# A change to a kernel

A Trainium2 kernel in raw Bass. Each change is traced through the code before it is run; then its result is given, and at the end why.

## The inputs

From the reference program:

~~~python
kernel_name = 'mk_xattn_seq_d1_seqx_r4_59fe81'
~~~

The reference program's inputs, by name, type and shape:

~~~text
x: float32 [2, 1024, 256]
ctx_1024: float32 [2, 77, 256]
L0_xattn_Wq_s: float32 [16, 256, 16]
L0_xattn_bq_s: float32 [16, 16]
L0_xattn_Wk_s: float32 [16, 256, 16]
L0_xattn_bk_s: float32 [16, 16]
L0_xattn_Wv_s: float32 [16, 256, 16]
L0_xattn_bv_s: float32 [16, 16]
L0_xattn_W1: float32 [256, 256]
L0_xattn_b1: float32 [256]
L0_xattn_g1: float32 [256]
L0_xattn_be1: float32 [256]
L0_xattn_Wq_c: float32 [16, 256, 16]
L0_xattn_bq_c: float32 [16, 16]
L0_xattn_Wk_c: float32 [16, 256, 16]
L0_xattn_bk_c: float32 [16, 16]
L0_xattn_Wv_c: float32 [16, 256, 16]
L0_xattn_bv_c: float32 [16, 16]
L0_xattn_W2: float32 [256, 256]
L0_xattn_b2: float32 [256]
L0_xattn_g2: float32 [256]
L0_xattn_be2: float32 [256]
L0_xattn_g3: float32 [256]
L0_xattn_be3: float32 [256]
L0_xattn_Wf1: float32 [256, 1024]
L0_xattn_bf1: float32 [1024]
L0_xattn_Wf2: float32 [1024, 256]
L0_xattn_bf2: float32 [256]
~~~

## The kernel

This version passes the check below. Parts that the changes do not touch are left out, as marked.

~~~python
from contextlib import ExitStack
import concourse.bass as bass
from concourse import mybir
ALU = mybir.AluOpType
ACT = mybir.ActivationFunctionType
AX = mybir.AxisListType
F32 = mybir.dt.float32
F32R = mybir.dt.float32r
BF16 = mybir.dt.bfloat16
P = 128
B, T, C, H, D = 2, 1024, 256, 16, 16
S_CTX = 77
FF = 4 * C
EPS = 1e-5
HI, LO = 0, 1
PASSES = [(HI, HI), (HI, LO), (LO, HI)]
KC = C // P
CHUNK = 512
CT = CHUNK // P
NCH = B * T // CHUNK
TILES = T // P
GH = 4
NG = B * H // GH
GW = GH * D
PARTS = 3
QP = [0, 0, 0, 1, 1, 2]
KP = [0, 1, 2, 0, 1, 0]
ROWS = D * len(QP)
Q_RUNS = [(0, 0, 3), (3, 1, 2), (5, 2, 1)]
K_RUNS = [(0, 0, 3), (3, 0, 2), (5, 0, 1)]
ROWS_S = ROWS + PARTS
SCALE = float(D) ** 0.5
NEG = -1e30
BANK = 512
M_BANKS = 3
S_BANKS = 3
P_SLOTS = 3
BQ_S, BK_S, BQ_C, BK_C, G1, BE1, G2, BE2, G3, BE3, BF1 = 0, 2, 4, 6, 8, 10, 12, 14, 16, 18, 20
NCOLS = 20 + FF // P
BV_S, B1, BV_C, B2, BF2 = range(5)
W1, WQ_C, W2 = 0, C, 2 * C
class Attention:
    def __init__(self, causal, keys, slots, before):
        self.causal, self.keys, self.slots = causal, keys, slots
        self.nb = len(slots)
# ... lines 46 to 83 left out
        self.before = before
    def first_unit(self, ui):
        return sum(u[0] < ui for u in self.units)
    def unit_width(self, u):
        ui, _, k = self.units[u]
        return min(BANK, self.steps[ui][1] - k * BANK)
    def units_to(self, g, ui=0):
        return self.unit0 + g * len(self.units) + self.first_unit(ui)
    def pieces_to(self, g, n=0):
        return self.piece0 + g * self.n_pieces + n
    def step_end(self, g, u):
        ui = self.units[u][0]
        return ui if u + 1 == len(self.units) or self.units[u + 1][0] != ui else None
    def probs_slot(self, g, ui):
        return (self.n_steps * g + ui + (not self.causal)) % P_SLOTS
    def slot_free(self, g, ui):
        step = self.n_steps * g + ui - P_SLOTS
        if step >= 0:
            return self.pieces_to(step // self.n_steps, sum(p[0] <= step % self.n_steps for p in self.pieces))
        if not self.before:
            return 0
        b = self.before
        last = max(n for n in range(NG * b.n_steps) if n % P_SLOTS == self.probs_slot(g, ui))
        return b.pieces_to(last // b.n_steps, sum(p[0] <= last % b.n_steps for p in b.pieces))
    def spread(self, costs):
        total, at, out = sum(costs), 0.0, []
        for c in costs:
            out.append(at / total)
            at += c
        return out
# ... lines 114 to 127 left out
SELF = Attention(True, T, slots=(0, 1, 2), before=None)
CROSS = Attention(False, S_CTX, slots=(2, 0, 3, 1, 4), before=SELF)
HALVED = (4, 5)
BANK_DONE = 3
USES = ("chunk", "shift", "rows", "turn", "qproj")
SELF_US, CROSS_US = 26.0, 6.5
END = NG * SELF_US
SELF_EARLY = [14, 18, 22, 26, 30, 36, 44]
def order():
# ... lines 137 to 145 left out
    def add(t, *what):
        events.append((t, 3, what))
    add(END + 2.0, "product", SELF, NG - 1, SELF.n_pieces - 1)
    for g in range(NG - 1):
        after = starts[g + 1]
# ... lines 151 to 157 left out
    for half, copied, inverted, divided in ((0, -4.5, -1.6, 7.5), (1, 2.4, 8.3, 14.6)):
# ... lines 159 to 168 left out
            add(END + 36.4 if g == 3 else nxt + 0.45 * CROSS_US, "product", CROSS, g, 1)
    copied = {(3, 0): END + 36.0, (3, 1): END + 37.5}
    packed = {1: END + 21.8, 2: END + 32.5, 3: END + 41.82}
    for g in range(NG - 1):
        nxt = crossed[g] + CROSS_US
        for n in range(2):
            add(copied.get((g, n), nxt + (0.46 + 0.5 * n) * CROSS_US), "copy", CROSS, g, n)
        if g < NG - 2:
            add(packed.get(g, nxt + 1.1 * CROSS_US), "packed", CROSS, g, None)
    for g, inverted, spread, divided in ((1, 24.6, 47.0, 57.0), (3, 50.0, 50.2, 60.0)):
        add(END + inverted, "inverted", CROSS, g, None)
        add(END + inverted + 0.1, "stored", CROSS, g, None)
        add(END + spread, "spread", CROSS, g, None)
        add(END + divided, "divided", CROSS, g, None)
    add(crossed[-1] + CROSS_US, "stored", CROSS, NG - 3, None)
    add(crossed[-1] + CROSS_US, "spread", CROSS, NG - 3, None)
    add(crossed[-1] + CROSS_US - 0.2, "inverted", CROSS, NG - 3, None)
    for n, t in enumerate([5.2 * SELF_US, 5.8 * SELF_US, END + 8.5, END + 15.6]):
        for half in range(2):
# ... lines 188 to 190 left out
        for kc in range(KC):
            add(t + 0.4 * kc, "turn", SELF, n, kc)
        for hh in range(2):
            add(t + (3.0 if n < 2 else 2.5) + 1.0 * hh, "qproj", SELF, n, hh)
            add(t + (5.0 if n < 2 else 4.5) + 1.0 * hh, "second", SELF, n, hh)
    for n, t in enumerate([END + 31.0, END + 31.1, END + 52.1, END + 58.2]):
        add(t, "bias", SELF, n)
    for g, t in enumerate([7.1 * SELF_US, 7.15 * SELF_US, 7.2 * SELF_US, END + 4.0]):
        add(t, "load", CROSS, g, None)
    for g, half, t in ((4, 0, 25.0), (5, 0, 25.1), (4, 1, 31.0), (5, 1, 31.1), (6, None, 41.9), (7, None, 46.9)):
        add(END + t, "load", CROSS, g, half)
    w2 = END + 62.0
    for n in range(2):
        for half in range(2):
            add(w2 + 3.0 * n + 1.5 * half, "rows", CROSS, n, half)
        add(w2 + 8.0 + 3.0 * n, "norm", CROSS, n)
    add(END + 40.0, "weights", SELF, 0)
    add(END + 45.6, "weights", SELF, 1)
    add(END + 63.0, "raw", SELF, 0)
# ... lines 210 to 213 left out
    for what in stream:
        if what[0] in USES:
# ... lines 216 to 220 left out
STREAM, RING = order()
USE_AT = {what: i for i, what in enumerate(RING)}
def dve_uses(use):
    return sum(what[0] != "turn" for what in RING[:use + 1])
ACT_NORMS = [0, 1, 2, 3, 2 * NCH + 1]
def at_least(eng, sem, value):
    if not isinstance(value, int) or value > 0:
        eng.wait_ge(sem, value)
def build(nc, x, w_qkv, w_ctx, w_mid, w_f1, w_f2, ctx_t, cols, rows, out):
    x_d = x.rearrange("b t c -> (b t) c").rearrange("(n p) c -> p n c", p=P)
    out_d = out.rearrange("b t c -> (b t) c").rearrange("(n p) c -> p n c", p=P)
    q_dram = nc.dram_tensor("q_parts", (PARTS, NG, GW, T), BF16).ap()
    k_dram = nc.dram_tensor("k_parts", (PARTS, NG, GW, T), BF16).ap()
    qc_dram = nc.dram_tensor("qc_parts", (PARTS, NG, GW, T), BF16).ap()
    recip_dram = nc.dram_tensor("recip_rows", (2, NG // 2, 2 * GH, T), F32).ap()
    qh_dram = nc.dram_tensor("qc_half_parts", (PARTS, 2, 2, GW, CHUNK), BF16).ap()
    kc_dram = nc.dram_tensor("kc_parts", (PARTS, NG, GW, S_CTX), BF16).ap()
    with ExitStack() as ctx:
        def sb(name, shape, dt=F32):
            return ctx.enter_context(nc.sbuf_tensor(name, shape, dt))
        def sem(name):
            return ctx.enter_context(nc.semaphore(name))
# ... lines 243 to 252 left out
        recips = sb("recips", [P, T])
# ... lines 254 to 259 left out
        with ExitStack() as self_only:
            arena_v = self_only.enter_context(nc.sbuf_tensor("arena_v", [P, NG * TILES * GW], F32))
# ... lines 262 to 267 left out
        with ExitStack() as between:
            xn_mid = between.enter_context(nc.sbuf_tensor("xn_mid", [P, 2, KC, CHUNK], F32))
# ... lines 270 to 286 left out
        with ExitStack() as attention_only:
            stacks = attention_only.enter_context(nc.sbuf_tensor("stacks", [ROWS_S, 6, GH, T], BF16))
            arena_p = attention_only.enter_context(nc.sbuf_tensor("arena_p", [P, P_SLOTS * GH * T], F32))
        q_stack = stacks[:, 0:5, :, :]
        q_cross = q_stack.rearrange("p n h t -> p n (h t)").rearrange("p n (s h t) -> p n s h t", s=2, h=GH)
        k_self = stacks[:, 3:6, :, :]
# ... lines 293 to 301 left out
        def scratch(*shape):
            n = 1
            for s in shape:
                n *= s
            a = arena_p[:, at[0]:at[0] + n]
            at[0] += n
            names = "abcd"[:len(shape)]
            if len(shape) == 1:
                return a
            return a.rearrange("p (" + " ".join(names) + ") -> p " + " ".join(names),
                               **{k: s for k, s in zip(names, shape)})
# ... lines 313 to 316 left out
        def normed_t(k, kc):
            return xn_mid[:, k % 2, kc, :] if NCH <= k < 2 * NCH else xn_t[:, k % 2, kc, :]
        ps = ctx.enter_context(nc.psum_tensor("ps", [P, 8, 512], F32))
        acc = ps[:, 6:8, :].rearrange("p b (j c) -> p (b j) c", c=C)
        out_region = ps[:, 6:8, :].rearrange("p b n -> p (b n)")
        def m_bank(use):
            return ps[:, S_BANKS + use % M_BANKS, :]
# ... lines 324 to 337 left out
        parts_out = [sem(f"parts_out{s}") for s in range(4)]
# ... lines 339 to 360 left out
        S1, S2 = Sems("self", SELF), Sems("cross", CROSS)
        of = {SELF: S1, CROSS: S2}
        scores, exps, pv = sem("scores"), sem("exps"), sem("pv")
# ... lines 364 to 371 left out
        U_KC, U_QC, U_H = 4 * NCH, 4 * NCH + 2, 4 * NCH + 2 + 2 * NCH
        def split_unit(u):
# ... lines 374 to 390 left out
            return CHUNK, c0 + hh, [(a.rearrange("p g r t -> (g r) p t"), 0, CHUNK)]
        def parts_landed(u):
            return 16 * sum(2 if U_KC <= v < U_QC else 1 for v in range(u % 4, u + 1, 4))
        def rest_of(u, width):
            return (rest_mid if u >= U_QC else rest)[:, u % 4, 0:width]
        def qproj_use(u):
            return USE_AT["qproj", SELF, (u - U_QC) // 2, u % 2]
        def split_from(u, width):
            return m_bank(qproj_use(u))[:, 0:width] if u >= U_QC else ps[:, unit_bank(u), 0:width]
        def unit_bank(u):
            if u < U_KC:
                return (2, 6, 7, 2)[u % 4]
            return (2, 6)[u % 2]
        def self_left(eng):
            eng.wait_ge(S1.recips_stored, 16 * (NG // 2))
            eng.wait_ge(S1.late_stored, 16)
        def pack_sums(eng, a, s, g, half=None):
            eng.wait_ge(s.out_copied, a.n_copies * (g + 1) + (half or 0))
            at_least(eng, s.recips_stored, 16 * (g // 2))
            if a.before and g < 2:
# ... lines 411 to 419 left out
            eng.dma_start(sums[r0:r0 + GW, :],
                          out_t[1::2 * D, g % 2, :].rearrange("h (s c) -> h s c", c=sums.shape[1]))\
                .then_inc(s.sums_in[g % 2], 16)
        def pack_heads(eng, a, s, g, half=None):
            eng.wait_ge(s.out_copied, a.n_copies * (g + 1) + (half or 0))
            r0 = GW * (g % 2)
            lo, hi = (0, T) if half is None else (half * CHUNK, (half + 1) * CHUNK)
            eng.dma_start(heads_out[r0:r0 + GW, g // 2, lo:hi],
                          out_t[0::2, g % 2, lo:hi])\
                .then_inc(s.late_heads if half else s.heads_in[g % 2], 16)
        block = ctx.enter_context(nc.Block())
        @block.sync
        def _(sp):
            sp.dma_start(xs[:, 0:CT, :], x_d[:, 0:CT, :]).then_inc(x_in[0], 16)
            sp.dma_start(col[:, :], cols).then_inc(col_in, 16)
            sp.dma_start(wqkv[:, :, :], w_qkv.rearrange("(k p) n -> p k n", p=P)).then_inc(wqkv_in, 16)
            for n in range(1, NCH):
                sp.dma_start(xs[:, n * CT:(n + 1) * CT, :], x_d[:, n * CT:(n + 1) * CT, :]).then_inc(x_in[n], 16)
                if n == 1:
                    sp.dma_start(row[:, :, :], rows.rearrange("(o r) c -> o r c", o=1).to_broadcast([P, 5, C]))\
# ... lines 440 to 443 left out
            def store_parts(u):
                width, _, dsts = split_unit(u)
                sp.wait_ge(split_p, u + 1)
                for dst, c0, w in dsts:
                    sp.dma_start(dst, parts[:, u % 4, :, c0:c0 + w]).then_inc(parts_out[u % 4], 16)
            def load_blocks(src, dst, which, gs, arrived, lo=0, hi=None, blks=range(len(QP))):
                for blk in blks:
                    r0, n = next((b * D + blk - b, n) for b, _, n in Q_RUNS if b <= blk < b + n)
                    sp.dma_start(dst[r0:r0 + (D - 1) * n + 1:n, :, lo:hi],
                                 src[which[blk], gs, :, lo:hi].rearrange("g (d h) t -> d g h t", d=D))\
                        .then_inc(arrived, 16)
            def load_half(half):
                lo, hi = half * CHUNK, (half + 1) * CHUNK
                arrived = S1.q_in[0] if half else half_in
                for slot in range(2):
                    sp.wait_ge(parts_out[slot], parts_landed(4 * half + slot))
                load_blocks(q_dram, q_stack[:, 0, :, :], QP, slice(0, 1), arrived, lo, hi)
                load_blocks(k_dram, k_self[:, 0, :, :], KP, slice(0, 1), arrived, lo, hi)
            def load_run(src, dst, g, arrived, blk, part, n, same):
                rows_of = src[part:part + (1 if same else n), g, :, :].rearrange("p (d h) t -> d p (h t)", d=D)
                sp.dma_start(dst[blk * D:(blk + n) * D, :, :].rearrange("p h t -> p (h t)"),
                             rows_of.to_broadcast([D, n, GH * T]) if same else rows_of).then_inc(arrived, 16)
            def load_half_stack(g, half, arrived, blk, part, n, same):
                rows_of = qh_dram[part:part + (1 if same else n), half, g - HALVED[0], :, :]
                rows_of = rows_of.rearrange("p (d h) t -> d p (h t)", d=D)
                to = q_cross[blk * D:(blk + n) * D, CROSS.slots[g % CROSS.nb], half, :, :].rearrange("p h t -> p (h t)")
                sp.dma_start(to, rows_of.to_broadcast([D, n, GH * CHUNK]) if same else rows_of).then_inc(arrived, 16)
            def load_stacks(a, g, runs=range(2 * len(Q_RUNS)), half=None):
                s, slot = of[a], a.slots[g % a.nb]
                if a.causal:
                    if g >= a.nb:
                        sp.wait_ge(scores, SELF.units_to(g - a.nb + 1))
                elif g < a.nb:
                    held = max(n for n in range(NG) if n % SELF.nb == slot % SELF.nb)
                    sp.wait_ge(scores, SELF.units_to(held + 1))
                else:
                    sp.wait_ge(scores, CROSS.units_to(g - a.nb + 1))
                for n in runs:
                    if half is not None:
                        load_half_stack(g, half, s.q_in[g % a.nb] if half else q_half[g % 2], *Q_RUNS[n], True)
                    elif n < len(Q_RUNS):
                        load_run(q_dram if a.causal else qc_dram, q_stack[0:ROWS, slot, :, :], g, s.q_in[g % a.nb],
                                 *Q_RUNS[n], True)
                    elif a.causal:
                        load_run(k_dram, k_self[0:ROWS, slot, :, :], g, s.q_in[g % a.nb],
                                 *K_RUNS[n - len(Q_RUNS)], False)
            def load_shift(a, g, use):
                sp.wait_ge(use_read, dve_uses(use))
                for k in range(PARTS):
                    n = GH * TILES
                    dst = q_stack[ROWS + k:ROWS + k + 1, a.slots[g % a.nb], :, :]
                    sp.dma_start(dst.rearrange("o h (i t) -> o (h i) t", t=P), shift_t[k * n:(k + 1) * n, :])\
                        .then_inc(of[a].shift_in[g % a.nb], 16)
            def store_recips(a, g, half=None):
                s = of[a]
                sp.wait_ge(s.recips_done, g // 2 + 1 + (half or 0))
                dst = recip_dram[0 if a.causal else 1, g // 2]
                if half is None:
                    sp.dma_start(dst.rearrange("h (s c) -> (h s) c", c=sums.shape[1]), sums[:, :])\
                        .then_inc(s.recips_stored, 16)
                else:
                    sp.dma_start(dst[:, half * CHUNK:(half + 1) * CHUNK]
                                 .rearrange("h (s c) -> h s c", c=sums_half.shape[2]), sums_half[:, half, :])\
                        .then_inc(s.late_stored if half else s.recips_stored, 16)
            def spread_recips(a, g, half=None):
                s = of[a]
                lo, hi = (0, T) if half is None else (half * CHUNK, (half + 1) * CHUNK)
                src = recip_dram[0 if a.causal else 1, g // 2][:, lo:hi]
                if half:
                    sp.wait_ge(s.late_stored, 16)
                else:
                    sp.wait_ge(s.recips_stored, 16 * (g // 2 + 1))
                at_least(sp, s.heads_done, g // 2)
                if a.before and g < 2:
                    sp.wait_ge(of[a.before].heads_done, NG // 2 + 1)
                sp.dma_start(recips[:, lo:hi],
                             src.rearrange("h (o t) -> h o t", o=1).to_broadcast([2 * GH, D, hi - lo]))\
                    .then_inc(s.late_recips if half else s.recips_in, 16)
            def self_loads(g, u):
                if g == NG - 1 and SELF.step_end(g, u) == 1:
                    sp.wait_ge(S1.v_set, NG)
                    sp.dma_start(wf1, w_f1.rearrange("(k p) n -> p k n", p=P)).then_inc(ff_in, 16)
                if g and u < 2 * len(Q_RUNS):
                    if g - 1 + SELF.nb < NG:
                        load_stacks(SELF, g - 1 + SELF.nb, [u])
                    if g == NG - 2:
                        sp.wait_ge(scores, SELF.units_to(NG - 2))
                        load_blocks(kc_dram, k_ctx.rearrange("p g h t -> p (g h) t"), KP, slice(0, NG), S2.k_in,
                                    blks=[u])
            def attention():
                for op, a, *what in STREAM:
                    if op == "use" and what[1][0] == "shift":
                        load_shift(a, what[1][2], what[0])
                    elif op == "packed":
                        pack_sums(sp, a, of[a], *what)
                        pack_heads(sp, a, of[a], *what)
                    elif op == "stored":
                        store_recips(a, *what)
                    elif op == "spread":
                        spread_recips(a, *what)
                    elif op == "score" and a.causal:
                        self_loads(*what)
                    elif op == "second":
                        store_parts(U_QC + 2 * what[0] + what[1])
                    elif op == "load":
                        g, half = what
                        for n in range(2) if half is None else [half]:
                            u = U_QC + 2 * (2 * (g // (NG // B)) + n) + g % (NG // B) // 2
                            sp.wait_ge(parts_out[u % 4], parts_landed(u))
                        load_stacks(a, g, range(len(Q_RUNS)), half)
                    elif op == "raw":
                        sp.wait_ge(split_p, U_H)
                        sp.wait_ge(ff_in, 16)
                        sp.dma_start(wf2, w_f2.rearrange("(k p) n -> p k n", p=P)).then_inc(ff_in, 16)
                pack_sums(sp, CROSS, S2, NG - 2)
                pack_heads(sp, CROSS, S2, NG - 2)
                pack_heads(sp, CROSS, S2, NG - 1)
                store_recips(CROSS, NG - 1)
                spread_recips(CROSS, NG - 1)
            def wait_parts(units):
                for slot in range(4):
                    sp.wait_ge(parts_out[slot], parts_landed(max(u for u in range(units) if u % 4 == slot)))
            for u in range(U_QC):
                if u in (NCH, 2 * NCH):
                    load_half(u // NCH - 1)
                if u == 3 * NCH:
                    wait_parts(2 * NCH)
                    load_stacks(SELF, 1)
                store_parts(u)
            load_stacks(SELF, 2)
            wait_parts(U_QC)
            attention()
            for n in range(NCH):
# ... lines 577 to 582 left out
        def _(pool):
            c = [0]
            def made(ins, n=1):
                ins.then_inc(consts, 1)
                c[0] += 1
# ... lines 588 to 612 left out
            def add_bias(k):
                n = k % NCH
                r = (B1, B2, BF2)[k // NCH]
                pool.wait_ge(ln_done, CT * (k + 1))
                if k == 0:
                    pool.wait_ge(row_in, 16)
                for j in range(CT):
                    xt = xs[:, n * CT + j, :]
                    ins = pool.tensor_tensor(xt, xt, row[:, r, :], ALU.add)
                ins.then_inc(bias_added, 1)
            def third_parts(*units):
                for u in units:
                    width, _, _ = split_unit(u)
                    p = parts[:, u % 4, :, 0:width]
                    pool.wait_ge(split_b, u + 1)
                    pool.tensor_tensor(p[:, 2, :], rest_of(u, width), p[:, 1, :], ALU.subtract)\
                        .then_inc(split_p, 1)
            def weight_halves(high, low, w, done):
                pool.tensor_copy(high, w).then_inc(done, 1)
                pool.wait_ge(done, 1)
                pool.tensor_tensor(low, w, high, ALU.subtract).then_inc(done, 1)
            def set_v(g):
                pool.wait_ge(acc_read, 2 * a_at["v", 1 + 2 * (g // (NG // B))] + 2)
                if g > 1:
                    pool.wait_ge(pv, SELF.pieces_to(g - 1))
                pool.tensor_copy(v_group[:, g % 2, :, :, 0::2],
                                 v_self[:, g, :, :].rearrange("p i (h d) -> p i h d", d=D)).then_inc(S1.v_set, 1)
            def set_v_ctx():
                pool.wait_ge(acc_read, 2 * a_at["vc", 0] + 2)
                pool.wait_ge(pv, SELF.pieces_to(NG - 1))
                pool.wait_ge(S1.masked, SELF.kt * (NG - 1) + 1)
                pool.memset(v_group[64:P, 0, :, :, :], 0.0).then_inc(S2.v_set, 1)
                pool.wait_ge(S2.v_set, 1)
                pool.memset(v_group[0:S_CTX, 0, :, :, 1::2], 1.0).then_inc(S2.v_set, 1)
                pool.tensor_copy(v_group[0:S_CTX, 0, :, :, 0::2],
                                 v_ctx[:, :, :].rearrange("p g (h d) -> p g h d", d=D)).then_inc(S2.v_set, 1)
            def split_shift(a, g):
                n = a.group0 + g
# ... lines 651 to 665 left out
            def mask(g, ui):
                pool.wait_ge(exps, SELF.units_to(g, ui + 1))
                for i, q0, w, off in SELF.steps[ui][0]:
                    blk = probs[:, SELF.probs_slot(g, ui), :, off:off + P]
                    pool.affine_select(out=blk, in_=blk, compare_op=ALU.is_ge, fill=0.0, base=0,
                                       pattern=[[0, GH], [1, P]], channel_multiplier=-1).then_inc(S1.masked, 1)
# ... lines 672 to 696 left out
            def low_half(k):
                for kc in range(KC):
                    pool.wait_ge(tp_read, 2 * k + kc + 1)
                    pool.tensor_tensor(xn_r[:, LO, k % 2, kc, :], xn_t[:, k % 2, kc, :], xn_r[:, HI, k % 2, kc, :],
                                       ALU.subtract).then_inc(xn_low_a, 1)
# ... lines 702 to 720 left out
            pool.wait_ge(acc_full, 2 * a_at["v", NCH - 1] + 2)
            pool.wait_ge(split_p, U_QC)
            made(pool.memset(probs[64:P, 2, :, SELF.steps[2][1]:T], 0.0))
            pool.wait_ge(consts, 10)
# ... lines 725 to 735 left out
        def _(act):
            def copy_half(k, kc, bank):
                p = k % 2
                gcol, bcol = ((G1, BE1), (G2, BE2), (G3, BE3))[k // NCH]
                act.wait_ge(tp_full, 2 * k + kc + 1)
                if kc == 0 and 2 <= k < NCH:
                    act.wait_ge(acc_full, 2 * a_at["v", k - 2] + 2)
                if kc == 0 and NCH + 2 <= k < 2 * NCH:
                    act.wait_ge(use_full, dve_uses(USE_AT["qproj", SELF, k - NCH - 2, 1]))
                if kc == 0 and 2 * NCH + 2 <= k:
                    act.wait_ge(ring_full, U_QC + 8 * (k - 2 * NCH - 2) + 8)
                    act.wait_ge(xn_low, KC * (k - 2 * NCH - 1))
                if kc == 0 and 2 <= k < NCH:
                    act.wait_ge(xn_low_a, KC * (k - 1))
                if k >= 2 * NCH or k < NCH:
                    nc.scalar.activation(xn_r[:, HI, p, kc, :], bank, ACT.Identity,
                                         scale=col[:, gcol + kc:gcol + kc + 1],
                                         bias=col[:, bcol + kc:bcol + kc + 1]).then_inc(xn_full, 1)
                nc.scalar.activation(normed_t(k, kc), bank, ACT.Identity,
                                     scale=col[:, gcol + kc:gcol + kc + 1],
                                     bias=col[:, bcol + kc:bcol + kc + 1]).then_inc(tp_read, 1)
            def copy_norm(k):
                for kc in range(KC):
                    copy_half(k, kc, ps[:, kc, :])
            def first_part(u):
                width, c, _ = split_unit(u)
                if u < U_QC:
                    act.wait_ge(ring_full, u + 1)
                else:
                    act.wait_ge(use_full, dve_uses(qproj_use(u)))
                if u >= 4:
                    act.wait_ge(parts_out[u % 4], parts_landed(u - 4))
                nc.scalar.activation(parts[:, u % 4, 0, 0:width], split_from(u, width), ACT.Identity,
                                     bias=col[:, c:c + 1]).then_inc(split_a, 1)
            def second_part(u):
                width, _, _ = split_unit(u)
                if u < U_QC:
                    act.wait_ge(split_v, u + 1)
                else:
                    act.wait_ge(use_read, dve_uses(qproj_use(u)))
                nc.scalar.activation(parts[:, u % 4, 1, 0:width], rest_of(u, width), ACT.Copy)\
                    .then_inc(split_b, 1)
            def split(units):
                first_part(units[0])
                for u, after in zip(units, units[1:]):
                    first_part(after)
                    second_part(u)
                second_part(units[-1])
            def exp(a, g, u):
                ui, h, k = a.units[u]
                unit, width = a.units_to(g) + u, a.unit_width(u)
                if u == 0 or a.units[u - 1][0] != ui:
                    at_least(act, pv, a.slot_free(g, ui))
                act.wait_ge(scores, unit + 1)
                nc.scalar.activation(probs[0:a.kp, a.probs_slot(g, ui), h, k * BANK:k * BANK + width],
                                     ps[0:a.kp, unit % S_BANKS, 0:width], ACT.Exp, scale=SCALE).then_inc(exps, 1)
            def copy_out(a, g, n):
                s = of[a]
                halves = a.n_copies if g < NG - 1 else 2
                act.wait_ge(pv, a.pieces_to(g, BANK_DONE + 1 if a.causal and halves == 2 and n == 0
                                            else (n + 1) * a.n_pieces // halves))
                if n == 0:
                    at_least(act, s.sums_in[g % 2], 16 * (g // 2))
                    at_least(act, s.heads_in[g % 2], 16 * (g // 2))
                    if a.before and g < 2:
                        act.wait_ge(S1.sums_in[g], 16 * (NG // 2 + 1 - g))
                        act.wait_ge(S1.heads_in[g], 16 * (NG // 2))
                        if g:
                            act.wait_ge(S1.late_sums, 16)
                            act.wait_ge(S1.late_heads, 16)
                w = T // halves
                nc.scalar.activation(out_t[:, g % 2, n * w:(n + 1) * w], out_region[:, n * w:(n + 1) * w],
                                     ACT.Copy).then_inc(s.out_copied, 1)
            def attention():
                for op, a, *what in STREAM:
                    if op == "score":
                        exp(a, *what)
                    elif op == "copy":
                        copy_out(a, *what)
                    elif op == "use" and what[1][0] == "turn":
                        copy_half(NCH + what[1][2], what[1][3], m_bank(what[0]))
                    elif op == "use" and what[1][0] == "qproj":
                        first_part(U_QC + 2 * what[1][2] + what[1][3])
                    elif op == "second":
                        second_part(U_QC + 2 * what[0] + what[1])
                copy_norm(2 * NCH)
                for n in range(CROSS.n_copies):
                    copy_out(CROSS, NG - 1, n)
                pack_sums(act, CROSS, S2, NG - 1)
            def apply_norm(k):
                p = k % 2
                act.wait_ge(ln_rstd, k + 1)
                if k >= 2:
                    act.wait_ge(tp_full, 2 * (k - 2) + 2)
                for j in range(CT):
                    nc.scalar.activation(xn[:, p, j, :], xs[:, k % NCH * CT + j, :], ACT.Identity,
                                         scale=rstd[:, p, j:j + 1], bias=neg_mean[:, p, j:j + 1]).then_inc(ln_done, 1)
# ... lines 833 to 844 left out
            split(range(4 * (NCH - 1), U_QC))
            act.wait_ge(split_p, U_QC)
            act.wait_ge(acc_full, 2 * a_at["vc", 0] + 2)
            act.wait_ge(tp_full, 2 * NCH)
            attention()
            apply_norm(2 * NCH + 1)
            def hidden(n):
                if n:
                    act.wait_ge(acc_full, 2 * a_at["f", n - 1] + 2)
                for f in range(FF // P):
                    u = U_H + n * (FF // P) + f
                    act.wait_ge(ring_full, u + 1 - 2 * NCH)
                    nc.scalar.activation(hid_r[:, HI, f, :], ps[:, 2 + u % 4, :], ACT.Relu,
                                         bias=col[:, BF1 + f:BF1 + f + 1]).then_inc(hid_full, 1)
                    at_least(act, hid_low, u - U_H - 1)
                    nc.scalar.activation(full[:, u % 2, :], ps[:, 2 + u % 4, :], ACT.Relu,
                                         bias=col[:, BF1 + f:BF1 + f + 1]).then_inc(hid_done, 1)
# ... lines 862 to 866 left out
        def _(pe):
            def turn_norm(k):
                i, p = k, k % 2
                pe.wait_ge(ln_done, CT * (k + 1))
                for kc in range(KC):
                    at_least(pe, tp_read, 2 * (i - 1) + kc + 1)
                    for j in range(CT):
                        ins = nc.tensor.transpose(ps[:, kc, j * P:(j + 1) * P], xn[:, p, j, kc * P:(kc + 1) * P],
                                                  identf[:, :])
                    ins.then_inc(tp_full, 1)
# ... lines 877 to 890 left out
            def project(u, k, weights, rhs, width, n_terms=KC):
                ring_free(u)
                for t in range(n_terms):
                    ins = nc.tensor.matmul(ps[:, unit_bank(u), 0:width], weights(t), rhs(t),
                                           start=(t == 0), stop=(t == n_terms - 1))
                ins.then_inc(ring_full, 1)
            def rows_product(key, lhs_t, rhs, n_k):
                i = a_at[key]
                for half in range(2):
                    at_least(pe, acc_read, 2 * (i - 1) + half + 1)
                    if key[0] == "v":
                        pe.wait_ge(split_v, 4 * key[1] + 2 + half)
                    for j in (2 * half, 2 * half + 1):
                        for k in range(n_k):
                            ins = nc.tensor.matmul(acc[:, j, :], lhs_t(k, j), rhs(k), start=(k == 0),
                                                   stop=(k == n_k - 1))
                    ins.then_inc(acc_full, 1)
# ... lines 908 to 923 left out
            def context():
# ... lines 925 to 929 left out
                pe.wait_ge(acc_read, 2 * i)
                pe.wait_ge(split_v, U_QC)
                for b in range(B):
                    for kc in range(KC):
# ... lines 934 to 936 left out
            def k_rows(a, n, g, h, lo):
                at = (g * GH + h) * S_CTX
                return k_self[0:n, a.slots[g % a.nb], h, lo:lo + P] if a.causal else k_ctx_row[0:n, at:at + P]
            def q_columns(a, g, n, h, lo, hi):
                slot = a.slots[g % a.nb]
                if a.causal or g not in HALVED:
                    return q_stack[0:n, slot, h, lo:hi]
                t0 = lo // CHUNK * CHUNK
                return q_cross[0:n, slot, lo // CHUNK, h, lo - t0:hi - t0]
            def chunk(use, a, g, c):
# ... lines 947 to 950 left out
                elif c == (a.late_chunk if g == 0 else 0):
# ... lines 952 to 954 left out
                    if not a.causal and g in HALVED:
                        pe.wait_ge(q_half[g % 2], 16 * len(Q_RUNS))
                    else:
                        pe.wait_ge(s.q_in[g % a.nb], 16 * n_loads)
                    if g == 0 and not a.causal:
                        pe.wait_ge(s.k_in, 16 * len(KP))
                elif not a.causal and g in HALVED and t == CT:
                    pe.wait_ge(s.q_in[g % a.nb], 16 * len(Q_RUNS) * (g // a.nb + 1))
                diagonal = a.causal and s0 + w == (t + 1) * P
                slot = a.slots[g % a.nb]
# ... lines 965 to 973 left out
            def shift_rows(use, a, g):
                pe.wait_ge(shift_step, 5 * (a.group0 + g + 1))
                dst = m_bank(use).bitcast(BF16)[0:PARTS * GH * TILES, 0:P]
                return nc.tensor.transpose(dst, shift[:, :, :].rearrange("p a b -> p (a b)"), identb[:, :])
            def rows(use, a, n, half):
                b, t0 = n // 2, n % 2 * CHUNK + 2 * half * P
                pe.wait_ge(of[a].heads_done, KC * (b + 1) + (a.causal and n == 3))
                if a.causal and n == 0:
                    pe.wait_ge(mid_in, 16)
                w0 = W1 if a.causal else W2
                for j in range(2):
                    for kc in range(KC):
                        ins = nc.tensor.matmul(m_bank(use)[:, j * C:(j + 1) * C],
                                               heads_out[:, KC * b + kc, t0 + j * P:t0 + (j + 1) * P],
                                               wmid[:, kc, w0:w0 + C], start=(kc == 0), stop=(kc == KC - 1))
                return ins
            def turn(use, n, kc):
                pe.wait_ge(ln_done, CT * (NCH + n + 1))
                for j in range(CT):
                    ins = nc.tensor.transpose(m_bank(use)[:, j * P:(j + 1) * P],
                                              xn[:, n % 2, j, kc * P:(kc + 1) * P], identf[:, :])
                return ins
            def qproj(use, n, hh):
                pe.wait_ge(tp_read, 2 * (NCH + n) + 2)
                for kc in range(KC):
                    ins = nc.tensor.matmul(m_bank(use), wmid[:, kc, WQ_C + hh * P:WQ_C + (hh + 1) * P],
                                           normed_t(NCH + n, kc), start=(kc == 0), stop=(kc == KC - 1))
                return ins
            def score(a, g, u):
                ui, h, k = a.units[u]
                unit = a.units_to(g) + u
                if u == 0:
                    pe.wait_ge(of[a].shift_in[g % a.nb], 16 * PARTS * (g // a.nb + 1))
                at_least(pe, exps, unit - S_BANKS + 1)
                for i, q0, w, off in a.steps[ui][0]:
                    lo, hi = max(off, k * BANK), min(off + w, (k + 1) * BANK)
                    if lo < hi:
                        ins = nc.tensor.matmul(ps[:, unit % S_BANKS, lo - k * BANK:hi - k * BANK],
# ... lines 1012 to 1014 left out
                                               start=True, stop=True)
                ins.then_inc(scores, 1)
            def product(a, g, n):
                ui, parts_of = a.pieces[n]
# ... lines 1019 to 1024 left out
                else:
                    pe.wait_ge(exps, a.units_to(g) + GH * (n + 1))
                    pe.wait_ge(s.v_set, 3)
                    if g:
                        pe.wait_ge(s.out_copied, a.n_copies * (g - 1) + n + 1)
                    else:
                        pe.wait_ge(of[a.before].out_copied, NG * a.before.n_copies + 1)
                slot = a.probs_slot(g, ui)
                for m, bank in parts_of:
# ... lines 1034 to 1043 left out
            def bank_free(use):
                if use < M_BANKS:
                    return
                held = RING[use - M_BANKS]
                if held[0] == "turn":
                    pe.wait_ge(tp_read, 2 * (NCH + held[2]) + held[3] + 1)
                else:
                    pe.wait_ge(use_read, dve_uses(use - M_BANKS))
            def attention(lo, hi=None):
                for op, a, *what in STREAM[lo:hi]:
                    if op == "score":
# ... lines 1055 to 1079 left out
            attention(SELF_EARLY[5], SELF_EARLY[6])
            pe.wait_ge(split_v, U_QC)
            pe.wait_ge(acc_read, 2 * a_at["vc", 0] + 2)
            pe.wait_ge(consts, 9)
            attention(SELF_EARLY[6], -1)
            pe.wait_ge(exps, CROSS.units_to(NG))
            def heads_product(k, s, w0):
                b, t0 = k % NCH // 2, k % 2 * CHUNK
                pe.wait_ge(s.heads_done, KC * (b + 1))
                rows_product(("w", k), lambda kc, j: heads_out[:, KC * b + kc, t0 + j * P:t0 + (j + 1) * P],
                             lambda kc: wmid[:, kc, w0:w0 + C], KC)
# ... lines 1091 to 1094 left out
            def feed_out(n):
                pe.wait_ge(hid_low, (FF // P) * (n + 1))
                if n == 0:
                    pe.wait_ge(wf2_halves, 2)
                    pe.wait_ge(S2.out_copied, CROSS.n_copies * NG)
                terms = [(k, hw, hx) for k in range(FF // P) for hx, hw in PASSES]
                rows_product(("f", n), lambda t, j: hid_r[:, terms[t][2], terms[t][0], j * P:(j + 1) * P],
                             lambda t: wf2r[:, terms[t][1], terms[t][0], :], len(terms))
            def hidden(n):
                k = 2 * NCH + n
                pe.wait_ge(xn_low, KC * (n + 1))
                for f in range(FF // P):
                    u = U_H + n * (FF // P) + f
                    ring_free(u)
                    terms = [(kc, hw, hx) for kc in range(KC) for hw, hx in PASSES]
                    for i, (kc, hw, hx) in enumerate(terms):
                        ins = nc.tensor.matmul(ps[:, 2 + u % 4, :], wf1r[hw][:, kc, f * P:(f + 1) * P],
                                               xn_r[:, hx, k % 2, kc, :], start=(i == 0),
                                               stop=(i == len(terms) - 1))
                    ins.then_inc(ring_full, 1)
# ... lines 1115 to 1122 left out
        def _(dve):
            def ln_sums(k):
                n, p = k % NCH, k % 2
                at_least(dve, ln_var, k)
                at_least(dve, ln_done, CT * (k - 1))
                for j in range(CT):
                    nc.vector.bn_stats(stats[:, j, :], xs[:, n * CT + j, :]).then_inc(ln_stats, 1)
                dve.wait_ge(ln_stats, CT * (k + 1))
                for j in range(CT):
                    ins = nc.vector.bn_aggr(mean_var[:, p, j, :], stats[:, j, :])
                ins.then_inc(ln_var, 1)
            def ln_apply(k):
                n, p = k % NCH, k % 2
                dve.wait_ge(ln_rstd, k + 1)
                if 2 <= k < NCH or NCH + 2 <= k < 2 * NCH or 2 * NCH <= k:
                    dve.wait_ge(tp_full, 2 * (k - 2) + 2)
                for j in range(CT):
                    nc.vector.tensor_scalar(xn[:, p, j, :], xs[:, n * CT + j, :], mean_var[:, p, j, 0:1],
                                            rstd[:, p, j:j + 1], ALU.subtract, ALU.mult).then_inc(ln_done, 1)
            def split(u):
                width, c, _ = split_unit(u)
                dve.wait_ge(split_a, u + 1)
                at_least(dve, split_p, u - 3)
                nc.vector.scalar_tensor_tensor(rest_of(u, width), split_from(u, width), col[:, c:c + 1],
                                               parts[:, u % 4, 0, 0:width], ALU.add, ALU.subtract)\
                    .then_inc(split_v if u < U_QC else use_read, 1)
            def add_v(n):
                b, i0 = n // 2, (n % 2) * CT
                for half in range(2):
                    dve.wait_ge(acc_full, 2 * a_at["v", n] + half + 1)
                    for j in (2 * half, 2 * half + 1):
                        dst = v_self[:, 4 * b:4 * b + 4, i0 + j, :]
                        ins = nc.vector.tensor_tensor(dst, acc[:, j, :].rearrange("p (g c) -> p g c", g=4),
                                                      row[:, BV_S, :].rearrange("p (g c) -> p g c", g=4), ALU.add)
                    ins.then_inc(acc_read, 1)
            def add_half(bank, n, half):
                xt = xs[:, n * CT + 2 * half:n * CT + 2 * half + 2, :]
                return nc.vector.tensor_tensor(xt, bank, xt, ALU.add)
            def add_rows(key, n, bias_k):
                i = a_at[key]
                dve.wait_ge(bias_added, bias_k + 1)
                for half in range(2):
                    dve.wait_ge(acc_full, 2 * i + half + 1)
                    add_half(acc[:, 2 * half:2 * half + 2, :], n, half).then_inc(acc_read, 1)
                dve.wait_ge(acc_read, 2 * i + 2)
# ... lines 1168 to 1181 left out
            def shift_rows(use, a, g):
                if a.group0 + g:
                    b, h = (a, g - 1) if g else (a.before, NG - 1)
                    dve.wait_ge(of[b].shift_in[h % b.nb], 16 * PARTS * (h // b.nb + 1))
                src = m_bank(use).bitcast(BF16)[0:PARTS * GH * TILES, 0:P]
                nc.vector.tensor_copy(shift_t[:, :], src).then_inc(use_read, 1)
            def rows(use, a, n, half):
                norm = (NCH if a.causal else 2 * NCH) + n
                dve.wait_ge(bias_added, norm - NCH + 1)
                add_half(m_bank(use).rearrange("p (j c) -> p j c", c=C), n, half).then_inc(use_read, 1)
                if half:
                    dve.wait_ge(use_read, dve_uses(use))
                    ln_sums(norm)
            def invert_sums(a, g, half=None):
                if half:
                    dve.wait_ge(of[a].late_sums, 16)
                else:
                    for p in range(2):
                        dve.wait_ge(of[a].sums_in[p], 16 * (g // 2 + 1 + (half == 0 and p == 0)))
                to = sums[:, :] if half is None else sums_half[:, half, :]
                nc.vector.reciprocal(to, to).then_inc(of[a].recips_done, 1)
            def divide_heads(a, g, half=None):
                s = of[a]
                if half:
                    dve.wait_ge(s.late_recips, 16)
                    dve.wait_ge(s.late_heads, 16)
                else:
                    dve.wait_ge(s.recips_in, 16 * (g // 2 + 1))
                    for p in range(2):
                        dve.wait_ge(s.heads_in[p], 16 * (g // 2 + 1))
                lo, hi = (0, T) if half is None else (half * CHUNK, (half + 1) * CHUNK)
                o = heads_out[:, g // 2, lo:hi]
                nc.vector.tensor_tensor(o, o, recips[:, lo:hi], ALU.mult).then_inc(s.heads_done, 1)
            def attention(lo, hi=None):
                for op, a, *what in STREAM[lo:hi]:
# ... lines 1217 to 1266 left out
            def xn_low_half(n):
                k = 2 * NCH + n
                for kc in range(KC):
                    dve.wait_ge(tp_read, 2 * k + kc + 1)
                    nc.vector.tensor_tensor(xn_r[:, LO, k % 2, kc, :], xn_t[:, k % 2, kc, :],
                                            xn_r[:, HI, k % 2, kc, :], ALU.subtract).then_inc(xn_low, 1)
            def hidden_low_halves(n, fs):
                for f in fs:
                    u = n * (FF // P) + f
                    dve.wait_ge(hid_done, u + 1)
                    nc.vector.tensor_tensor(hid_r[:, LO, f, :], full[:, (U_H + u) % 2, :], hid_r[:, HI, f, :],
                                            ALU.subtract).then_inc(hid_low, 1)
# ... lines 1279 to 1297 left out
def kernel(x, ctx_1024, **w):
# ... lines 1299 to 1302 left out
    def flat(name):
        return w[name].transpose(1, 0, 2).reshape(C, H * D)
    def by_channel(a):
        return a.reshape(-1, NG // B, GH, D).transpose(0, 1, 3, 2).reshape(a.shape[0], H * D)
    def channel_cols(v):
        return v.reshape(-1, P).T
# ... lines 1309 to 1324 left out
    args = [nc.dram_tensor(f"in_{k}", v.shape, mybir.dt.from_np(v.dtype), kind="ExternalInput").ap()
            for k, v in arrays.items()]
    out = nc.dram_tensor("out", (B, T, C), F32, kind="ExternalOutput").ap()
# ... lines 1328 to 1331 left out
~~~

## The check

Each version is built for the chip and then run in the instruction-level simulator with its race detector on. The run must end, and the outputs must be finite and agree with the reference within bounds. A version can fail by a data race, a semaphore race, a deadlock, NaN or inf, wrong values, a read of memory that it has not written, or a refusal by the build. The simulator fills memory that was never written with NaN and refuses most reads of bytes that still belong to an earlier tile. The race detector takes semaphore waits and drains, with what follows from them, as order. Queue order serves between TensorE's matmuls and transposes, except in the row-tile case below; on another engine it does not order a compute instruction's write after an earlier compute instruction's read, whatever the distance. It also counts as data races, when nothing orders them, two engines on one PSUM bank and 32-partition quadrant, reads included; two matmuls from different row tiles of one tiling mode into one bank and quadrant; and two Pool instructions in which different Q7 cores both read or both write the same 16 partitions, the cores being counted from each operand's start partition. A wait on an engine's compute instruction covers its earlier compute instructions. Most reads of SBUF or PSUM bytes last written under another tensor's name are refused, padding included.

## Change 1, to the kernel above

~~~diff
--- before.py
+++ after.py
@@ -175,7 +175,7 @@
             add(copied.get((g, n), nxt + (0.46 + 0.5 * n) * CROSS_US), "copy", CROSS, g, n)
         if g < NG - 2:
             add(packed.get(g, nxt + 1.1 * CROSS_US), "packed", CROSS, g, None)
-    for g, inverted, spread, divided in ((1, 24.6, 47.0, 57.0), (3, 50.0, 50.2, 60.0)):
+    for g, inverted, spread, divided in ((1, 24.6, 45.0, 57.0), (3, 50.0, 53.0, 60.0)):
         add(END + inverted, "inverted", CROSS, g, None)
         add(END + inverted + 0.1, "stored", CROSS, g, None)
         add(END + spread, "spread", CROSS, g, None)
@@ -197,7 +197,7 @@
         add(t, "bias", SELF, n)
     for g, t in enumerate([7.1 * SELF_US, 7.15 * SELF_US, 7.2 * SELF_US, END + 4.0]):
         add(t, "load", CROSS, g, None)
-    for g, half, t in ((4, 0, 25.0), (5, 0, 25.1), (4, 1, 31.0), (5, 1, 31.1), (6, None, 41.9), (7, None, 46.9)):
+    for g, half, t in ((4, 0, 25.0), (5, 0, 25.1), (4, 1, 31.0), (5, 1, 31.1), (6, None, 36.2), (7, None, 42.0)):
         add(END + t, "load", CROSS, g, half)
     w2 = END + 62.0
     for n in range(2):
@@ -427,6 +427,32 @@
             eng.dma_start(heads_out[r0:r0 + GW, g // 2, lo:hi],
                           out_t[0::2, g % 2, lo:hi])\
                 .then_inc(s.late_heads if half else s.heads_in[g % 2], 16)
+        def load_run(eng, src, dst, g, arrived, blk, part, n, same):
+            rows_of = src[part:part + (1 if same else n), g, :, :].rearrange("p (d h) t -> d p (h t)", d=D)
+            eng.dma_start(dst[blk * D:(blk + n) * D, :, :].rearrange("p h t -> p (h t)"),
+                          rows_of.to_broadcast([D, n, GH * T]) if same else rows_of).then_inc(arrived, 16)
+        def load_late_stack(eng, g):
+            for half in range(2):
+                u = U_QC + 2 * (2 * (g // (NG // B)) + half) + g % (NG // B) // 2
+                eng.wait_ge(parts_out[u % 4], parts_landed(u))
+            eng.wait_ge(scores, CROSS.units_to(g - CROSS.nb + 1))
+            slot = CROSS.slots[g % CROSS.nb]
+            for run in Q_RUNS:
+                load_run(eng, qc_dram, q_stack[0:ROWS, slot, :, :], g, S2.q_in[g % CROSS.nb], *run, True)
+        def spread_recips(eng, a, g, half=None):
+            s = of[a]
+            lo, hi = (0, T) if half is None else (half * CHUNK, (half + 1) * CHUNK)
+            src = recip_dram[0 if a.causal else 1, g // 2][:, lo:hi]
+            if half:
+                eng.wait_ge(s.late_stored, 16)
+            else:
+                eng.wait_ge(s.recips_stored, 16 * (g // 2 + 1))
+            at_least(eng, s.heads_done, g // 2)
+            if a.before and g < 2:
+                eng.wait_ge(of[a.before].heads_done, NG // 2 + 1)
+            eng.dma_start(recips[:, lo:hi],
+                         src.rearrange("h (o t) -> h o t", o=1).to_broadcast([2 * GH, D, hi - lo]))\
+                .then_inc(s.late_recips if half else s.recips_in, 16)
         block = ctx.enter_context(nc.Block())
         @block.sync
         def _(sp):
@@ -459,10 +485,6 @@
                     sp.wait_ge(parts_out[slot], parts_landed(4 * half + slot))
                 load_blocks(q_dram, q_stack[:, 0, :, :], QP, slice(0, 1), arrived, lo, hi)
                 load_blocks(k_dram, k_self[:, 0, :, :], KP, slice(0, 1), arrived, lo, hi)
-            def load_run(src, dst, g, arrived, blk, part, n, same):
-                rows_of = src[part:part + (1 if same else n), g, :, :].rearrange("p (d h) t -> d p (h t)", d=D)
-                sp.dma_start(dst[blk * D:(blk + n) * D, :, :].rearrange("p h t -> p (h t)"),
-                             rows_of.to_broadcast([D, n, GH * T]) if same else rows_of).then_inc(arrived, 16)
             def load_half_stack(g, half, arrived, blk, part, n, same):
                 rows_of = qh_dram[part:part + (1 if same else n), half, g - HALVED[0], :, :]
                 rows_of = rows_of.rearrange("p (d h) t -> d p (h t)", d=D)
@@ -482,10 +504,10 @@
                     if half is not None:
                         load_half_stack(g, half, s.q_in[g % a.nb] if half else q_half[g % 2], *Q_RUNS[n], True)
                     elif n < len(Q_RUNS):
-                        load_run(q_dram if a.causal else qc_dram, q_stack[0:ROWS, slot, :, :], g, s.q_in[g % a.nb],
+                        load_run(sp, q_dram if a.causal else qc_dram, q_stack[0:ROWS, slot, :, :], g, s.q_in[g % a.nb],
                                  *Q_RUNS[n], True)
                     elif a.causal:
-                        load_run(k_dram, k_self[0:ROWS, slot, :, :], g, s.q_in[g % a.nb],
+                        load_run(sp, k_dram, k_self[0:ROWS, slot, :, :], g, s.q_in[g % a.nb],
                                  *K_RUNS[n - len(Q_RUNS)], False)
             def load_shift(a, g, use):
                 sp.wait_ge(use_read, dve_uses(use))
@@ -505,20 +527,6 @@
                     sp.dma_start(dst[:, half * CHUNK:(half + 1) * CHUNK]
                                  .rearrange("h (s c) -> h s c", c=sums_half.shape[2]), sums_half[:, half, :])\
                         .then_inc(s.late_stored if half else s.recips_stored, 16)
-            def spread_recips(a, g, half=None):
-                s = of[a]
-                lo, hi = (0, T) if half is None else (half * CHUNK, (half + 1) * CHUNK)
-                src = recip_dram[0 if a.causal else 1, g // 2][:, lo:hi]
-                if half:
-                    sp.wait_ge(s.late_stored, 16)
-                else:
-                    sp.wait_ge(s.recips_stored, 16 * (g // 2 + 1))
-                at_least(sp, s.heads_done, g // 2)
-                if a.before and g < 2:
-                    sp.wait_ge(of[a.before].heads_done, NG // 2 + 1)
-                sp.dma_start(recips[:, lo:hi],
-                             src.rearrange("h (o t) -> h o t", o=1).to_broadcast([2 * GH, D, hi - lo]))\
-                    .then_inc(s.late_recips if half else s.recips_in, 16)
             def self_loads(g, u):
                 if g == NG - 1 and SELF.step_end(g, u) == 1:
                     sp.wait_ge(S1.v_set, NG)
@@ -540,13 +548,16 @@
                     elif op == "stored":
                         store_recips(a, *what)
                     elif op == "spread":
-                        spread_recips(a, *what)
+                        if a.causal:
+                            spread_recips(sp, a, *what)
                     elif op == "score" and a.causal:
                         self_loads(*what)
                     elif op == "second":
                         store_parts(U_QC + 2 * what[0] + what[1])
                     elif op == "load":
                         g, half = what
+                        if g > HALVED[1]:
+                            continue
                         for n in range(2) if half is None else [half]:
                             u = U_QC + 2 * (2 * (g // (NG // B)) + n) + g % (NG // B) // 2
                             sp.wait_ge(parts_out[u % 4], parts_landed(u))
@@ -559,7 +570,7 @@
                 pack_heads(sp, CROSS, S2, NG - 2)
                 pack_heads(sp, CROSS, S2, NG - 1)
                 store_recips(CROSS, NG - 1)
-                spread_recips(CROSS, NG - 1)
+                spread_recips(sp, CROSS, NG - 1)
             def wait_parts(units):
                 for slot in range(4):
                     sp.wait_ge(parts_out[slot], parts_landed(max(u for u in range(units) if u % 4 == slot)))
@@ -812,6 +823,10 @@
                         exp(a, *what)
                     elif op == "copy":
                         copy_out(a, *what)
+                    elif op == "load" and what[0] > HALVED[1]:
+                        load_late_stack(act, what[0])
+                    elif op == "spread" and not a.causal:
+                        spread_recips(act, a, *what)
                     elif op == "use" and what[1][0] == "turn":
                         copy_half(NCH + what[1][2], what[1][3], m_bank(what[0]))
                     elif op == "use" and what[1][0] == "qproj":
~~~

### Trace

1. The diff, in order.
 - Stream times: CROSS "spread" g=1 moves 47.0→45.0 and g=3 moves 50.2→53.0. CROSS "load" g=6 moves 41.9→36.2 and g=7 moves 46.9→42.0.
 - `load_run` and `spread_recips` become shared helpers with an `eng` argument. `load_late_stack(eng, g)` is new. It touches `parts_out`, `scores`, `S2.q_in`, `q_stack` and `qc_dram`.
 - SP: the local helpers are removed, calls pass `sp`, CROSS "spread" is skipped, and loads with g>5 are skipped. The tail spread of g=7 stays on SP.
 - ACT: its attention loop issues loads g=6,7 and CROSS spreads g=1,3,5.

2. Names and legality. `load_stacks` calls `load_run(sp, ...)`, which resolves to the outer function. ACT receives `what=[g, half]` for both operations, and `spread_recips(act, a, *what)` has matching arguments. ACT already issues DMAs through `pack_sums(act, CROSS, S2, NG - 1)`, and its plain DMAs are hardware-generated. Source and destination shapes and dtypes are unchanged. This closes the build side.

3. Does the late load wait for the same data? U_KC=16, U_QC=18, U_H=26. For g=6, `18 + 2*(2*1+half) + 2//2` gives u=23 and 25; g=7 gives the same. `parts_landed(23)` covers v=3,7,11,15,19,23, which is 96. `parts_landed(25)` covers v=1,5,9,13,17,21,25 with 17 counted twice, which is 128. No later unit stores into those slots, so these are final values. The units were stored by SP at "second", and ACT's own `second_part` for them is earlier in its stream than 36.2. ACT is not waiting on itself. Closed.

4. Is the destination slot free? g=6: `slots[1]=0`, wait `units_to(2)`. g=7: `slots[2]=3`, wait `units_to(3)`. The previous holders are g=1 and g=2. Their score matmuls come after their chunk reads on PE, and a wait on a PE instruction covers its earlier ones. g=4 uses slot 1 and g=5 uses slot 2, so neither overlaps. `load_shift` writes rows from ROWS upwards, while these loads write rows below ROWS. No race.

5. Can `q_in` be met by different increments? q_in[1] takes 3×16 from SP for g=1, then 3×16 from ACT for g=6. ACT issues only after g=1's scores, and PE waited for g=1's 48 before them. All 48 have therefore landed. q_in[2] behaves the same for g=2 and g=7. The Trainium skill's DMA page warns that overlapping DMAs on one semaphore can fill each other's count; here the first group is complete before the second is issued.

6. The `recips` buffer across two queues.
 - g=1: waits `S2.recips_stored>=16` and `S1.heads_done>=5`. Three full self divisions and two halves make 5, so the self readers are done.
 - g=3: 32 and `S2.heads_done>=1`. g=5: 48 and >=2.
 - g=7, on SP: 64 and >=3.
 Each division waits `recips_in` at its exact count before incrementing `heads_done`, so the ACT→SP hand-over is ordered both in memory and in semaphore counts. Store g=3 cannot complete before store g=1, since `pack_sums` for g=3 waits `recips_stored` 16. The DRAM rows `recip_dram[1, g//2]` are distinct. Closed.

7. Does SP lose an order it had from the removed waits? The later `pack_heads` calls for g=4..7 overwrite `heads_out`, which the self "rows" matmuls read. `pack_heads` waits `out_copied`; that copy waited `pv` of the same group, and those PE products lie behind the self rows in PE's queue. The "raw" load of `wf2` may overlay something, and its placement is left out. Before it, SP still performs `store_recips` g=5 with `recips_done>=3`, a DVE instruction after the "weights" entries at 40.0 and 45.6 if those run on DVE. The coverage that spread g=3 gave is therefore largely retained.

8. Can ACT's in-order queue deadlock? Spread g=3 at 53.0 waits for division g=1, which DVE issues at 57.0. ACT's exps placed between these are held, so PE scores needing `exps` are held too. The question is whether DVE, before 57.0, needs a PE use that sits behind such a score.
 - `inverted` g=3 at 50.0 needs packs at 32.5 and 41.82: earlier.
 - Qproj uses end near 26.5, and the self turns end near 23.4. CROSS rows start at 62.0.
 - Only chunk or shift uses of g=7 could fall there. Their placement is in `order`, partly left out. The old code put spread g=3 on SP at 50.2, where it held SP until the same division; a g=7 shift load issued after it would have waited for 57.0's division. The printed group length of 6.5 and the g=3 copies at 36.0 put group 7's start near 52, with its chunks before that. No printed line places a use in 53–57.
 The cycle is not shown; it remains the main risk.

9. Spread g=1 at 45.0: inverted at 24.6, stored at 24.7, self halves divided by 14.6. Every producer is earlier on its own queue. ACT's preceding work does not depend on it. Closes.

10. Spread g=5 at `crossed[-1]+6.5`: the inversion is 0.2 earlier and "stored" is at the same time on SP. It also waits for `heads_done>=2`, from division g=3 at 60.0. That division needs `recips_in` 32, issued by ACT at 53.0, and heads of g=2,3 packed long before. The copies of g=6 fall at about `crossed[7]+6.24`, before this spread. The final cross norm and copies follow the stream. DVE work ahead of division g=3 needs none of them by any printed line.

11. Loads g=6 at 36.2 and g=7 at 42.0 on ACT: their score waits are for groups 1 and 2, finished around END+15 and END+24. PE's progress there uses exps earlier in ACT's queue. No cycle.

12. Weighing. Data and semaphore ordering close by explicit waits. The riskiest new access is the ACT write into `recips` for g=3, closed by `at_least(eng, s.heads_done, g // 2)`. That wait also carries the one open possibility, a hang through a DVE use placed between 53.0 and 57.0, which the printed times do not support. The forecast is a pass.

Verdict before the run: it passes the check (chance of passing: 77 in 100).

### Result

The version deadlocked.

~~~text
DeadlockException: Deadlock detected!
simulate(): machine quiescent with 42 timeline(s) still parked — deadlock:
  core 0 I-2128: parked on SemWait { wait: SyncWait { sync_type: semaphore, id: 188, ant_name: Some("cross_heads_done"), wait_mode: sem_ge_imm, wait_value: Some(1), wait_reg: None }, receive_overhead_ns: 4 }
  core 0 I-437: parked on SemWait { wait: SyncWait { sync_type: semaphore, id: 180, ant_name: Some("cross_out_copied"), wait_mode: sem_ge_imm, wait_value: Some(10), wait_reg: None }, receive_overhead_ns: 0 }
  core 0 I-5454: parked on SemWait { wait: SyncWait { sync_type: semaphore, id: 190, ant_name: Some("exps"), wait_mode: sem_ge_imm, wait_value: Some(394), wait_reg: None }, receive_overhead_ns: 29 }
  core 0 I-7385: parked on SemWait { wait: SyncWait { sync_type: semaphore, id: 192, ant_name: Some("use_full"), wait_mode: sem_ge_imm, wait_value: Some(398), wait_reg: None }, receive_overhead_ns: 7 }
~~~

## Trying a fix

Step 8's cycle is real: ACT is parked on `cross_heads_done` 1 in spread g=3 at 53.0, PE likely on `exps` 394, DVE on `use_full` 398 before division g=1 at 57.0. The 50.2→53.0 line, now on ACT, must pass 57.0 yet precede 60.0.

~~~diff
--- before.py
+++ after.py
@@ -176,5 +176,5 @@
         if g < NG - 2:
             add(packed.get(g, nxt + 1.1 * CROSS_US), "packed", CROSS, g, None)
-    for g, inverted, spread, divided in ((1, 24.6, 45.0, 57.0), (3, 50.0, 53.0, 60.0)):
+    for g, inverted, spread, divided in ((1, 24.6, 45.0, 57.0), (3, 50.0, 57.2, 60.0)):
         add(END + inverted, "inverted", CROSS, g, None)
         add(END + inverted + 0.1, "stored", CROSS, g, None)
~~~

At 57.2 ACT reaches the wait only after every exp that DVE's work before 57.0 can need, and division g=3 at 60.0 still follows its spread. Spread g=5 waits for that division and comes later. The buffer and semaphore waits are unchanged. The risk is a race that the hang hid, such as the `wf2` load on SP without the wait of the removed spread, or a reordering in the left-out part of `order`. Chance of passing: 84 in 100.

The patched version passed the check.

The run confirms that spread g=3 stood too early on ACT; the patched version was not run on a chip. The patch cures the cycle and adds no wait. Its gap to division g=3 shrinks from 7.0 to 2.8. "must pass 57.0" is too strong: moving the g=1 division before 53.0, or leaving this spread on SP, is another place to mend. "Spread g=5 ... comes later" was guessed from the left-out `crossed` times.

## Why change 1 failed

The deciding rule is that the ACT and DVE queues are strict FIFO, from the Trainium skill's TensorE page; the code supplies the waits. In the passing kernel SP issued this spread, also ahead of the division it waits for, but that wait stopped only SP while ACT went on with the exponentials. A chip would hang in the same way (not run).

The trace in hindsight. Step 8 drew the right cycle and then dismissed it: "No printed line places a use in 53–57." It assumed that group 7's chunks all lay before its own estimated start near 52. The message shows that the estimate is too early: `cross_out_copied` had not reached 10, so the second copy of g=4, at `crossed[4] + 12.74`, lies behind ACT's wait at 53.0. That puts `crossed[4]` after END+40.26 and, at 6.5 per group, group 7 after about END+59.8. Step 8 was therefore also wrong to admit only uses of g=7 to the window; uses of earlier groups could fall there. The placement of the chunk uses is in the omitted part of `order`, so nothing printed supports "chunks before that".

Step 12 then took the missing placement as evidence against the hang, though it left the question open.

Step 4 has wrong slots: with `slots=(2, 0, 3, 1, 4)`, g=4 uses slot 4 and g=5 slot 2; slot 1 belongs to g=3. Its conclusion of no overlap with slots 0 and 3 stands.

Step 10 likewise relied on stream order for spread g=5 and division g=3. By the step 8 estimate, 58.5 precedes 60.0, so the trace's own figures left that closure unproved. The later group times that the message implies put this spread after the division, which the patched version leaves at 60.0.

Step 7 stated without support that the store of g=5 comes before the "raw" load. That store stands at `crossed[-1] + CROSS_US`. If `crossed[-1]` is group 7's time, the same estimate puts it after about END+66.3, behind "raw" at END+63.0, so it cannot stand in for the removed wait. The patched version passed the race detector without that wait, but the placement of `wf2` is left out, so the printed lines do not show why.

To carry over. When a DMA with a semaphore wait moves from SP to an in-order compute queue, check that the event it waits for stands earlier in the shared stream. If it stands later, check whether its producer can be reached without any work queued behind the wait.
